# A change to a kernel

A Trainium2 kernel in raw Bass. Each change is traced through the code before it is run; then its result is given, and at the end why.

## The inputs

From the reference program:

~~~python
kernel_name = 'mk_sandwich_d1_jaxref_r8_cf1b76'
~~~

The reference program's inputs, by name, type and shape:

~~~text
L0_attn_x: float32 [16, 256, 256]
L0_attn_W_Q: float32 [16, 256, 128]
L0_attn_W_K: float32 [16, 256, 128]
L0_attn_W_V: float32 [16, 256, 128]
L0_attn_W_O: float32 [16, 128, 256]
L0_attn_b_Q: float32 [16, 128]
L0_attn_b_K: float32 [16, 128]
L0_attn_b_V: float32 [16, 128]
L0_attn_b_O: float32 [256]
L0_ffn_gate_W_packed: int32 [2048, 128]
L0_ffn_gate_scales: float32 [2048, 8]
L0_ffn_up_W_packed: int32 [2048, 128]
L0_ffn_up_scales: float32 [2048, 8]
L0_ffn_down_W_packed: int32 [256, 1024]
L0_ffn_down_scales: float32 [256, 64]
~~~

## The kernel

This version passes the check below. Parts that the changes do not touch are left out, as marked.

~~~python
import concourse.bass as bass
from concourse import mybir
from contextlib import ExitStack
F32 = mybir.dt.float32
F32R = mybir.dt.float32r
I32 = mybir.dt.int32
F16 = mybir.dt.float16
ALU = mybir.AluOpType
ACT = mybir.ActivationFunctionType
P = 128
D = 256
KT = D // P
HEADS = 16
E = 128
SEQ = 256
CHUNK = 512
TT = CHUNK // P
TOKENS = 16 * SEQ
NCH = TOKENS // CHUNK
HG = 4
EPS = 1e-5
MASKED = -100000.0 * float(E) ** 0.5
SCALE = float(E) ** -0.5
MLP = 2048
NT = MLP // P
BLK = 32
PIECES = 3 * NT
GELU_C = 0.7978845608028654
GELU_A = 0.044715
def both(a, b, h):
    return (a, h), (b, h if a == "q" else h + 1)
PAIRS = [both("q", "k", 0), both("q", "k", 1), both("v", "v", 0), both("v", "v", 2),
# ... lines 33 to 39 stand in the diff
def piece_of_step(n):
    c, j = n // HEADS, n % HEADS
    if c and j in W4_SLOTS:
# ... lines 43 to 54 stand in the diff
        self.sem, self.value = sem, value
    def add(self, ins, by=1):
        ins.then_inc(self.sem, by)
        self.value += by
        return self.value
def split_count(kind, h):
    return 1 + [(kind, h) in pair for pair in PAIRS].index(True)
STEPS_ALL = NCH * HEADS
def step_plan(n):
    last = STEPS_ALL - 1
    if n == last:
        return [("gu", 0), ("T", n), ("out", n - 3), ("z", n - 2), ("pT", n - 1), ("gu", 1)]
# ... lines 67 to 72 stand in the diff
    if n > 2:
        plan += [("out", n - 3)]
    if n % HEADS == HEADS - 2:
# ... lines 76 to 85 stand in the diff
        plan = step_plan(n)
        if n > 1 and ("scores", n + 1) in plan:
            plan.remove(("z", n - 2))
            plan.insert(plan.index(("scores", n + 1)) + 1, ("z", n - 2))
        yield from ((n, kind, m) for kind, m in plan)
FULLS = ("q", "k", "v", "z", "xT")
LAST_Z = ("z", STEPS_ALL - 1)
def whole(kind, m):
    return kind == "v" and m % 2 == 1
def full_key(n, kind, m):
    if kind == "xT":
        return (kind, n // HEADS + 1, m)
    if kind == "v":
        return (kind, n // HG, m)
    return (kind, m)
def full_places():
    place = {("xT", 0, 0): 0, ("xT", 0, 1): 1, ("q", 0): 2, ("k", 0): 3}
    gates, late, at = {}, [], len(place)
    for n, kind, m in STEPS:
        if kind == "gu" and m < 2:
            gates[m] = at
            at += 1
        elif kind in FULLS:
            key = full_key(n, kind, m)
            if kind == "z" and n == STEPS_ALL:
                at = place["z", m - 1] + FB
# ... lines 112 to 120 left out
def bank_of(key):
    return PLACE[key] % FB
def nth(key):
    return ORDER[PLACE[key]] + 1
def split(key):
    return SPLITS[PLACE[key]] + 1
def copied(key):
    return COPIES[PLACE[key]] + 1
class Memory:
    def __init__(self, nc, ctx):
        def sb(name, shape, dt=F32):
            return ctx.enter_context(nc.sbuf_tensor(name, shape, dt))
        self.ident = sb("ident", [P, P])
        self.power = sb("power", [P, TT])
# ... lines 135 to 141 left out
        self.w4_all = [big[:, s, :].rearrange("p (n r e) -> p n r e", r=2, e=P) for s in range(2)]
        self.wo_p = [sb(f"wo_{s}", [P, HEADS, D], F32R) for s in ("hi", "lo")]
        self.raw = sb("w_raw", [P, RAW, 2, D])
        self.bias_q = sb("bias_q", [P, HEADS])
        self.bias_k = sb("bias_k", [P, HEADS])
        self.bias_v = sb("bias_v", [P, HEADS])
        self.bias_o = sb("bias_o", [P, D])
        self.x_in = sb("x_in", [P, TT, D])
        self.x_res = sb("x_res", [P, TT, D])
        self.stream = sb("stream", [P, TT, D])
        self.xnT = [sb(f"xnT_{s}", [P, KT, CHUNK], F32R) for s in ("hi", "lo")]
        self.qT = [[sb(f"qT{i}_{s}", [P, 2, P], F32R) for s in ("hi", "lo")] for i in range(2)]
        self.kT = [[sb(f"kT{i}_{s}", [P, CHUNK], F32R) for s in ("hi", "lo")] for i in range(2)]
        self.q_early = [sb(f"q_early{i}", [P, 2, P]) for i in range(2)]
        self.k_early = [sb(f"k_early{i}", [P, 2, P]) for i in range(2)]
        self.v = [sb(f"v_{s}", [P, TT // 2, HG * E], F32R) for s in ("hi", "lo")]
# ... lines 158 to 160 left out
        self.pT = [sb(f"pT_{s}", [P, 2, 2, P], F32R) for s in ("hi", "lo")]
        self.turned = sb("turned", [P, 4, 3, 2, 32])
        self.back = [sb(f"back{i}", [P, 4, 3, 2, 32]) for i in range(2)]
        self.zT = [sb(f"zT_{s}", [P, CHUNK], F32R) for s in ("hi", "lo")]
        self.nmax = [[sb(f"nmax{i}{b}", [P, 2]) for b in range(2)] for i in range(2)]
        self.sums = [sb(f"sums{i}", [P, 4]) for i in range(2)]
        self.rsum = [sb(f"rsum{i}", [P, 4]) for i in range(2)]
# ... lines 168 to 172 left out
        self.stats = sb("stats", [P, TT, 6])
        self.mv = sb("mv", [P, TT, 2])
        self.var_eps = sb("var_eps", [P, TT])
        self.rstd = sb("rstd", [P, TT])
# ... lines 177 to 183 left out
        self.fbank = [bank(f"fbank{i}", [P, 512]) for i in range(FB)]
        self.ubank = [bank(f"ubank{i}", [P, 512]) for i in range(UB)]
        self.obank = [bank(f"obank{i}", [P, 2, D]) for i in range(2)]
        self.gbank = [*(self.fbank[GATES[i] % FB] for i in range(2)), self.fbank[bank_of(LAST_Z)]]
        self.hbank = [self.ubank[(2 * STEPS_ALL - UB + i) % UB] for i in range(3)]
    def parts_of(self, pair):
        (kind, h), _ = pair
# ... lines 191 to 195 left out
class Signals:
    def __init__(self, nc, ctx):
        def sem(name):
            return ctx.enter_context(nc.semaphore(name))
# ... lines 200 to 202 left out
        self.bias = sem("bias_loaded")
        self.const = sem("const_ready")
        self.words = sem("words_loaded")
        self.spread = sem("words_spread")
        self.w4 = sem("w4_dequantised")
        self.w4_hi = sem("w4_hi")
# ... lines 209 to 214 stand in the diff
        self.stored = sem("x1_stored")
        self.var = sem("variance_ready")
        self.rstd = sem("rstd_ready")
        self.xn = sem("xn_ready")
        self.full = sem("full_ready")
        self.hi = sem("full_hi")
        self.lo = sem("full_lo")
        self.late = sem("v_late_copied")
        self.scores = sem("scores_ready")
        self.masked = sem("masked_ready")
        self.exp = sem("exp_ready")
        self.rsum = sem("sums_inverted")
# ... lines 227 to 236 left out
        self.xT = sem("x1nT_ready")
# ... lines 238 to 240 left out
        self.up = sem("up_ready")
        self.sq = sem("square_ready")
        self.arg = sem("tanh_argument_ready")
        self.tanh = sem("tanh_ready")
        self.inter = sem("inter_ready")
        self.iT_hi = sem("inter_hi")
# ... lines 247 to 267 stand in the diff
        return [("down", j)] + ahead
    return ahead + [("down", j)]
MLP_STEPS = [(c, j, kind, m) for c in range(NCH) for j in range(NT) for kind, m in mlp_plan(c, j)]
def slot(n):
    c, m = n // NT, n % NT
    if c == 0 and m < 4:
# ... lines 274 to 305 stand in the diff
        sp.dma_start(mem.words[:], words_v[:, n * P:(n + 1) * P]).then_inc(s.words, 16)
        sp.dma_start(mem.scale[:], scales_v[:, n * P:(n + 1) * P].unsqueeze(1).broadcast_to(
            [P // 16, 16, P])).then_inc(s.words, 16)
    def w4_store(n):
# ... lines 310 to 329 stand in the diff
            bq, bk, bv, bo = biases
# ... lines 331 to 345 stand in the diff
        if done is not None:
# ... lines 347 to 369 stand in the diff
        if c < NCH - 1:
# ... lines 371 to 383 stand in the diff
        if bias is None:
            return act.activation(dst, bank, ACT.Copy)
        return act.activation(dst, bank, ACT.Identity, bias=bias)
    def queries(n, i, bank, bias):
        by_half = bank.rearrange("p (b r e) -> p b r e", r=2, e=P)
        full(n, mem.qT[i][0][:], by_half[:, :, 1, :], bias)
        act.activation(mem.q_early[i][:], by_half[:, :, 0, :], ACT.Identity,
                       bias=bias).then_inc(s.hi, 1)
    def keys(n, i, bank, bias):
        by_half = bank.rearrange("p (b r e) -> p b r e", r=2, e=P)
        full(n, mem.kT[i][0][:], bank, bias)
        act.activation(mem.k_early[i][:], by_half[:, :, 0, :], ACT.Identity,
                       bias=bias).then_inc(s.hi, 1)
    def exps(u, i, b):
        act.wait_ge(s.masked, u + 1)
        pr, nmax, sums = mem.probs[b], mem.nmax[i][b], mem.sums[i][:, 2 * b:2 * b + 2]
        act.activation(pr[:, 0:P], pr[:, 0:P], ACT.Exp, bias=nmax[:, 0:1],
                       scale=-1.0, accum_out=sums[:, 0:1])
        act.activation(pr[:, P:384], pr[:, P:384], ACT.Exp, bias=nmax[:, 1:2],
                       scale=-1.0, accum_out=sums[:, 1:2]).then_inc(s.exp, 1)
    def w4_hi(n):
        act.wait_ge(s.w4, n + 1)
        if n:
            act.wait_ge(s.w4_stored, n * 32)
        act.activation(mem.w4_hi[:], mem.w4[:], ACT.Copy).then_inc(s.w4_hi, 1)
# ... lines 409 to 414 left out
                       scale=GELU_C * GELU_A).then_inc(s.tanh, 1)
    def inter_hi(n, j):
        act.wait_ge(s.inter, n + 1)
        act.activation(mem.iT[j % 4][0], mem.act_v[j % 2], ACT.Copy).then_inc(s.iT_hi, 1)
    def weights_hi(n):
# ... lines 420 to 435 stand in the diff
            key = full_key(n, kind, m)
            count, bank = nth(key), mem.fbank[bank_of(key)][:]
            if kind == "q":
                queries(count, h % 2, bank, mem.bias_q[:, h:h + 1])
            elif kind == "k":
                keys(count, h % 2, bank, mem.bias_k[:, h:h + 1])
                for pair in pairs_of_step(n):
                    weights_hi(pair)
# ... lines 444 to 446 left out
            elif whole(kind, m):
                full(count, mem.v_late[:, m // 2, :], bank).then_inc(s.late, 1)
            elif kind == "v":
                full(count, mem.v[0][:, m // 2, :], bank).then_inc(s.hi, 1)
            elif kind == "z":
                full(count, mem.zT[0][:], bank, mem.bias_v[:, h:h + 1]).then_inc(s.hi, 1)
            else:
                full(count, mem.xnT[0][:, m, :], bank).then_inc(s.hi, 1)
        elif kind == "pT":
            act.wait_ge(s.back, 64 * (m + 1))
            act.activation(mem.pT[0][:].rearrange("p u b (a j) -> p (u b) a j", j=32),
                           mem.back[m % 2][:, :, 0:2].rearrange("p a u b j -> p (u b) a j"),
                           ACT.Copy).then_inc(s.pT_hi, 1)
        elif kind == "scores":
            for b in range(2):
                exps(2 * m + b, h % 2, b)
        elif kind == "gu":
            square(m, m)
            if m:
                inter_hi(m - 1, m - 1)
            tanh(m, m)
    act.wait_ge(s.w4_stored, PIECES * 32)
    act.wait_ge(s.words, PIECES * 32)
    for c, j, kind, m in MLP_STEPS:
        n = c * NT + m
        if kind == "xT":
            for kt in range(KT):
                act.wait_ge(s.xT, c * KT + kt + 1)
                act.activation(mem.xnT[0][:, kt, :], (mem.gbank, mem.hbank)[kt][0][:],
                               ACT.Copy).then_inc(s.xT_hi, 1)
        elif kind == "gu":
# ... lines 478 to 486 stand in the diff
                ins = act.activation(mem.stream[:, 2 * i:2 * i + 2, :], mem.obank[i][:], ACT.Copy)
            ins.then_inc(s.down_used, 1)
def tensor_program(nc, pe, mem, s):
    def three(out, a, b, start, stop, skip=False):
        nc.tensor.matmul(out, a[0], b[0], start=start, stop=False, skip_group_check=skip)
        nc.tensor.matmul(out, a[0], b[1], start=False, stop=False, skip_group_check=skip)
        return nc.tensor.matmul(out, a[1], b[0], start=False, stop=stop, skip_group_check=skip)
    def bank_free(place):
        before = place - FB
        if before in COPIES:
            pe.wait_ge(s.late, COPIES[before] + 1)
        elif before >= 0:
            pe.wait_ge(s.lo, SPLITS[before] + 1)
    def project(bank, h, which):
        for kt in range(KT):
            last = three(bank[:], [p[:, h, which, kt, :] for p in mem.wqk_p],
                         [p[:, kt, :] for p in mem.xnT], kt == 0, kt == KT - 1)
        last.then_inc(s.full, 1)
    def transpose_x(src, kt, bank):
        for t in range(TT):
            last = nc.tensor.transpose(bank[:, t * P:(t + 1) * P], src[:, t, kt:D:KT], mem.ident[:])
        return last
    def scores(u, i, b):
        bank, o = mem.ubank[u % UB], b * SEQ
        nc.tensor.matmul(bank[:, 0:P], mem.q_early[i][:, b, :], mem.k_early[i][:, b, :],
                         start=True, stop=True)
        three(bank[:, P:384], [p[:, b, :] for p in mem.qT[i]],
              [p[:, o:o + SEQ] for p in mem.kT[i]], True, True).then_inc(s.scores, 1)
# ... lines 515 to 540 stand in the diff
            key = full_key(n, kind, m)
            bank = mem.fbank[bank_of(key)]
            bank_free(PLACE[key])
        if kind in ("q", "k"):
            if kind == "q" and m < HEADS:
                pe.wait_ge(s.w_split, split_count("k", m))
            if kind == "q" and h == 0:
                pe.wait_ge(s.lo, split(("xT", m // HEADS, KT - 1)))
# ... lines 549 to 555 stand in the diff
            if m == 0 and c == 0:
                pe.wait_ge(s.w_split, split_count("v", first + HG - 1))
            for kt in range(KT):
                last = three(bank[:].rearrange("p (h e) -> p h e", h=HG),
                             [p[:, kt, m * P:(m + 1) * P] for p in mem.xnT],
                             [p[:, first:first + HG, kt, :] for p in mem.wv_p],
                             kt == 0, kt == KT - 1)
            last.then_inc(s.full, 1)
        elif kind == "scores":
            pe.wait_ge(s.lo, split(("k", m)))
            for b in range(2):
# ... lines 567 to 569 left out
                scores(u, h % 2, b)
        elif kind == "z":
            if m % HG == 0:
                pe.wait_ge(s.lo, split(("v", m // HG, TT - 2)))
                pe.wait_ge(s.late, copied(("v", m // HG, TT - 1)))
            e0 = (m % HG) * E
# ... lines 576 to 584 left out
            last.then_inc(s.full, 1)
        elif kind == "out":
            pe.wait_ge(s.lo, split(("z", m)))
            if h == 0 and m:
                pe.wait_ge(s.out_used, m // HEADS)
            if m < HEADS:
                pe.wait_ge(s.w_split, split_count("o", m))
            for t in range(TT):
                last = three(mem.obank[t // 2][:, t % 2, :],
                             [p[:, t * P:(t + 1) * P] for p in mem.zT],
                             [p[:, h, :] for p in mem.wo_p],
                             h == 0 and t % 2 == 0, h == HEADS - 1, skip=True)
            if h == HEADS - 1:
                last.then_inc(s.out, 1)
        elif kind == "gu":
            if m == 0:
                pe.wait_ge(s.lo, split(("xT", NCH, KT - 1)))
            if m < 2:
                bank_free(GATES[m])
                pe.wait_ge(s.masked, 2 * STEPS_ALL - 2 + m)
            else:
                pe.wait_ge(s.inter, before_in_slot(m) + 1)
            gate_up(m)
    for c, j, kind, m in MLP_STEPS:
# ... lines 609 to 615 stand in the diff
            ahead = c * NT + m
            if ahead == 4:
                pe.wait_ge(s.lo, split(LAST_Z))
                pe.wait_ge(s.masked, 2 * STEPS_ALL)
            elif m == NT:
                pe.wait_ge(s.xT_lo, c * KT + KT)
            else:
                pe.wait_ge(s.inter, before_in_slot(ahead) + 1)
            gate_up(ahead)
        else:
            pe.wait_ge(s.iT_hi, n + 1)
            pe.wait_ge(s.iT_lo, n + 1)
            if m == 0:
                pe.wait_ge(s.out_used, NCH)
                if c:
# ... lines 631 to 641 stand in the diff
    xn, x_in, x_res = mem.stream, mem.x_in, mem.x_res
    def after(ins):
        chain.add(ins)
        dve.wait_ge(s.dve, chain.value)
    def full(n, dst, hi, bank, bias=None):
        dve.wait_ge(s.hi, n)
        if bias is None:
            ins = dve.tensor_tensor(dst, bank, hi.bitcast(F32), ALU.subtract)
        else:
            ins = dve.scalar_tensor_tensor(dst, bank, bias, hi.bitcast(F32), ALU.add, ALU.subtract)
        ins.then_inc(s.lo, 1)
    def queries(n, i, bank, bias):
        full(n, mem.qT[i][1][:], mem.qT[i][0][:],
             bank.rearrange("p (b r e) -> p b r e", r=2, e=P)[:, :, 1, :], bias)
    def mask_scores(u, i, b):
        bank, pr, nmax = mem.ubank[u % UB], mem.probs[b], mem.nmax[i][b]
        dve.wait_ge(s.scores, u + 1)
        if u >= 2:
            dve.wait_ge(s.turned, u - 1)
        for lo, hi, part, mask in ((0, P, 0, mem.mask[:, P:SEQ]), (P, 384, 1, mem.mask[:])):
            last = dve.tensor_tensor_reduce(
                out=pr[:, lo:hi], in0=bank[:, lo:hi], in1=mask, scale=-SCALE, scalar=3.0e38,
# ... lines 664 to 671 stand in the diff
        after(last)
    def moments():
        for t in range(TT):
            last = dve.bn_aggr(mem.mv[:, t, :], mem.stats[:, t, :])
        last.then_inc(s.var, 1)
    def standardise(dst, src, t):
        for i in (t, t + 1):
            last = dve.tensor_scalar(dst[:, i, :], src[:, i, :], mem.mv[:, i, 0:1],
                                     mem.rstd[:, i:i + 1], ALU.subtract, ALU.mult)
        return last
    def finish_x1(part, c):
        if part in (0, 1):
            stats_of(xn, 2 * part)
        elif part == 2:
            moments()
        elif part in (3, 4):
            dve.wait_ge(s.rstd, x1_norm(c))
# ... lines 689 to 707 stand in the diff
    def spread(n):
        dve.wait_ge(s.words, n * 32 + 32)
        if n:
            dve.wait_ge(s.w4, n)
        after(dve.tensor_scalar(mem.spread[:], mem.words[:], 0xF0, 12, ALU.bitwise_and,
                                ALU.logical_shift_left))
        after(dve.scalar_tensor_tensor(mem.spread[:], mem.words[:], 0xF, mem.spread[:],
# ... lines 715 to 717 left out
        after(dve.tensor_scalar(mem.spread[:], mem.spread[:], 0x70007, 9, ALU.bitwise_and,
# ... lines 719 to 723 left out
    def extra(c, j, place):
        for part in X1_AT.get((j, place), ()) if c else ():
            finish_x1(part, c)
        for part in NEXT_AT.get((j, place), ()):
            norm_next_x(part, c)
        piece = piece_of_step(c * HEADS + j)
        if piece is not None and place == ("end" if j % HG == 1 else "sum"):
            spread(piece)
    def argument(n, j):
        dve.wait_ge(s.sq, n + 1)
        dve.scalar_tensor_tensor(mem.th[j % 2], mem.th[j % 2], 1.0 / GELU_A,
                                 mem.gbank[slot(n)][:], ALU.add, ALU.mult).then_inc(s.arg, 1)
    def gated(n, j):
        dve.wait_ge(s.tanh, n + 1)
        act_v = mem.act_v[j % 2]
        after(dve.scalar_tensor_tensor(act_v, mem.th[j % 2], 1.0, mem.gbank[slot(n)][:],
                                       ALU.add, ALU.mult))
# ... lines 741 to 765 stand in the diff
            key = full_key(n, kind, m)
            if whole(kind, m):
                if m == TT - 1:
                    extra(c, j, "end")
                continue
            count, bank = split(key), mem.fbank[bank_of(key)][:]
            if kind == "q":
                queries(count, h % 2, bank, mem.bias_q[:, h:h + 1])
            elif kind == "k":
                full(count, mem.kT[h % 2][1][:], mem.kT[h % 2][0][:], bank, mem.bias_k[:, h:h + 1])
            elif kind == "v":
                full(count, mem.v[1][:, m // 2, :], mem.v[0][:, m // 2, :], bank)
            elif kind == "z":
                full(count, mem.zT[1][:], mem.zT[0][:], bank, mem.bias_v[:, h:h + 1])
                if n < STEPS_ALL - 1:
                    invert_sums(n + 1, (n + 1) % 2)
                    extra(c, j, "sum")
            else:
                full(count, mem.xnT[1][:, m, :], mem.xnT[0][:, m, :], bank)
        elif kind == "T":
# ... lines 786 to 803 left out
        elif kind == "out" and m == STEPS_ALL - 4:
            dve.wait_ge(s.turned, 2 * STEPS_ALL)
            gated(0, 0)
        elif kind == "out" and h == HEADS - 1:
            dve.wait_ge(s.out, m // HEADS + 1)
            for i in range(2):
                last = dve.tensor_tensor(xn[:, 2 * i:2 * i + 2, :], mem.obank[i][:],
                                         mem.bias_o[:].unsqueeze(1).broadcast_to([P, 2, D]),
                                         ALU.add)
            last.then_inc(s.out_used, 1)
            dve.wait_ge(s.out_used, m // HEADS + 1)
    y = mem.stream
    def finish_y(part, c):
        if part in (0, 1):
            if c:
                dve.wait_ge(s.down_used, c)
            stats_of(y, 2 * part)
            if part == 1:
                moments()
        elif part in (2, 3):
            dve.wait_ge(s.rstd, y_norm(c))
            after(standardise(y, y, 2 * (part - 2)))
        else:
            t = 2 * (part - 4)
# ... lines 828 to 841 stand in the diff
        elif part in (2, 3):
            dve.wait_ge(s.rstd, y_next_norm(c))
            last = standardise(x_in, x_in, 2 * (part - 2))
            if part == 3:
                last.then_inc(s.xn, 1)
    def between(c, j):
        if j < 6:
            finish_y(j, c)
        elif 7 <= j < 11 and c < NCH - 1:
            norm_next_y(j - 7, c)
    for c, j, kind, m in MLP_STEPS:
        n = c * NT + m
        if kind == "xT":
            for kt in range(KT):
                dve.wait_ge(s.xT_hi, c * KT + kt + 1)
                dve.tensor_tensor(mem.xnT[1][:, kt, :], (mem.gbank, mem.hbank)[kt][0][:],
                                  mem.xnT[0][:, kt, :].bitcast(F32),
                                  ALU.subtract).then_inc(s.xT_lo, 1)
        elif kind == "gu":
            argument(n, m)
            if n >= 2:
                dve.wait_ge(s.iT_lo, n - 1)
            gated(n, m)
            if c == 0 and m < 9:
                for part in ((0, 1) if m == 4 else (m - 3,)):
# ... lines 867 to 874 stand in the diff
    pool.memset(mem.power[:], -0.5).then_inc(s.const, 1)
    pool.wait_ge(s.pool, 2)
    pool.affine_select(out=mem.ident[:], in_=mem.ident[:], compare_op=ALU.not_equal, fill=1.0,
                       base=0, pattern=[[-1, P]], channel_multiplier=1).then_inc(s.const, 1)
    pool.affine_select(out=mem.mask[:, P:SEQ], in_=mem.mask[:, P:SEQ], compare_op=ALU.is_ge,
                       fill=MASKED, base=0, pattern=[[-1, P]],
                       channel_multiplier=1).then_inc(s.const, 1)
    pool.wait_ge(s.const, 3)
    chain = Tally(s.pool, 2)
    def roots(count):
        pool.wait_ge(s.var, count)
# ... lines 886 to 891 stand in the diff
            pool.wait_ge(s.w4_stored, n * 32)
        pair = mem.spread[:].bitcast(F16).rearrange("p (w r) -> p r w", r=2)
        chain.add(pool.tensor_scalar(mem.scale[:], mem.scale[:], 16384.0, 1.0, ALU.mult, ALU.mult))
        pool.wait_ge(s.pool, chain.value)
        for r in range(2):
            last = pool.tensor_tensor(mem.w4[:, r, :], pair[:, r, :], mem.scale[:], ALU.mult)
        last.then_inc(s.w4, 1)
    def w4_lo(n):
        pool.wait_ge(s.w4_hi, n + 1)
# ... lines 901 to 908 stand in the diff
                last = pool.tensor_scalar(pr[:, lo:hi], pr[:, lo:hi], mem.rsum[i][:, at:at + 1],
                                          1.0, ALU.mult, ALU.mult)
            last.then_inc(s.probs, 1)
    def weights_lo(n):
        pool.wait_ge(s.w_hi, n + 1)
# ... lines 914 to 920 stand in the diff
        pool.wait_ge(s.iT_hi, n + 1)
        hi, lo = mem.iT[j % 4]
        pool.tensor_tensor(lo, mem.act_v[j % 2], hi.bitcast(F32),
                           ALU.subtract).then_inc(s.iT_lo, 1)
    for n, kind, m in STEPS:
        c, j = n // HEADS, n % HEADS
        if kind == "T":
# ... lines 928 to 930 left out
            piece = piece_of_step(n - 1) if n else None
            if piece is not None:
                scaled(piece)
                w4_lo(piece)
            if c and j == X1_ROOTS:
                roots(x1_norm(c))
            if j == NEXT_ROOTS:
                roots(next_norm(c))
        elif kind == "pT":
            pool.wait_ge(s.pT_hi, m + 1)
            hi, lo = mem.pT
            pool.tensor_tensor(lo[:].rearrange("p u b (a j) -> p (u b) a j", j=32),
                               mem.back[m % 2][:, :, 0:2].rearrange("p a u b j -> p (u b) a j"),
                               hi[:].bitcast(F32).rearrange("p u b (a j) -> p (u b) a j", j=32),
                               ALU.subtract).then_inc(s.pT_lo, 1)
        elif kind == "gu" and m:
            inter_lo(m - 1, m - 1)
# ... lines 948 to 959 stand in the diff
    x1 = nc.dram_tensor("x1_scratch", (TOKENS, D), F32, kind="Internal").ap()
    x1_v = x1.rearrange("(t p) d -> p t d", p=P)
    w4_v = [nc.dram_tensor(f"w4_{s}_scratch", (P, PIECES, 2, P), F32, kind="Internal").ap()
            for s in ("hi", "lo")]
    turned_v = nc.dram_tensor("turned_scratch", (2, 4, 32, 4, 192), F32, kind="Internal").ap()
    with ExitStack() as ctx:
        mem, s = Memory(nc, ctx), Signals(nc, ctx)
        block = ctx.enter_context(nc.Block())
        @block.sync
        def _(sp):
            load_program(sp, mem, s, x_v, w_pairs, (bq, bk, bv, bo), words, scales, w4_v, x1_v,
                         turned_v, out_v)
# ... lines 972 to 983 left out
def kernel(**inputs):
# ... lines 985 to 991 left out
    for kind in "qkv":
# ... lines 993 to 996 left out
    def columns(kind):
        gate, up = (given[f"ffn_{m}_{kind}"].reshape(q, P, 2, -1).transpose(3, 0, 2, 1)
# ... lines 999 to 1020 left out
~~~

## The check

Each version is built for the chip and then run in the instruction-level simulator with its race detector on. The run must end, and the outputs must be finite and agree with the reference within bounds. A version can fail by a data race, a semaphore race, a deadlock, NaN or inf, wrong values, a read of memory that it has not written, or a refusal by the build. The simulator fills memory that was never written with NaN and refuses most reads of bytes that still belong to an earlier tile.

## Change 1, to the kernel above

~~~diff
--- before.py
+++ after.py
@@ -33,7 +33,7 @@
          both("q", "k", 2), both("q", "k", 3)]
 for h in range(0, HEADS - HG, HG):
     PAIRS += [both("o", "o", h), both("q", "k", h + 4), both("q", "k", h + 5), both("o", "o", h + 2),
-              both("v", "v", h + 4), both("v", "v", h + 6), both("q", "k", h + 6),
+              both("q", "k", h + 6), both("v", "v", h + 4), both("v", "v", h + 6),
               both("q", "k", h + 7)]
 PAIRS += [both("o", "o", HEADS - HG), both("o", "o", HEADS - 2)]
 FIRST_PAIRS = 4
@@ -43,12 +43,15 @@
         piece = (c - 1) * len(W4_SLOTS) + W4_SLOTS.index(j)
         return piece if piece < PIECES else None
     return None
+def w4_place(unit):
+    q, r = unit // 3, unit % 3
+    return 4 * q + 2 * r if r < 2 else 2 * NT + 2 * q
 def pairs_of_step(n):
     first = FIRST_PAIRS + 2 * n
     return range(first, min(first + 2, len(PAIRS)))
 RAW = 2
 FB, UB = 3, 3
-W4_SLOTS = [1, 3, 5, 7, 9, 11, 13]
+W4_SLOTS = [1, 3, 5, 7, 9, 11, 13, 15]
 X1_ROOTS, NEXT_ROOTS = 6, 13
 class Tally:
     def __init__(self, sem, value=0):
@@ -67,6 +70,9 @@
     if n == last + 1:
         return [("out", n - 3), ("z", n - 2), ("pT", n - 1), ("gu", 2), ("out", n - 2),
                 ("z", n - 1), ("gu", 3), ("out", n - 1)]
+    values = [("v", t) for t in range(TT)]
+    if n == 0:
+        return [("q", 1), ("k", 1), ("scores", 0), *values, ("T", 0), ("scores", 1)]
     plan = [("q", n + 1), ("k", n + 1), ("T", n)]
     if n % HEADS == HEADS - 2:
         plan += [("xT", 0)]
@@ -76,10 +82,8 @@
         plan += [("xT", 1)]
     if n > 1:
         plan += [("z", n - 2)]
-    if n > 0:
-        plan += [("pT", n - 1)]
-    values = [("v", t) for t in range(TT)] if n % HG == 1 else []
-    return plan + (values + [("scores", n + 1)] if n == 1 else [("scores", n + 1)] + values)
+    plan += [("pT", n - 1), ("scores", n + 1)]
+    return plan + values if n > 1 and n % HG == 1 else plan
 STEPS = [(n, kind, m) for n in range(STEPS_ALL + 1) for kind, m in step_plan(n)]
 def vector_steps():
     for n in range(STEPS_ALL + 1):
@@ -209,6 +213,10 @@
         self.w4_lo = sem("w4_lo")
         self.w4_stored = sem("w4_stored")
         self.w4_all = [sem(f"w4_loaded{q}") for q in range(NT // 2)]
+        self.first_x = [sem(f"first_x_loaded{t}") for t in range(TT)]
+        self.first_xn = sem("first_xn_ready")
+        self.first_xT = sem("first_half_xT_ready")
+        self.first_hi = sem("first_half_xT_hi")
         self.x = sem("x_loaded")
         self.xres = sem("x_res_loaded")
         self.res_used = sem("residual_added")
@@ -247,21 +255,25 @@
         self.iT_lo = sem("inter_lo")
         self.down = sem("down_ready")
         self.down_used = sem("down_evacuated")
+        self.last_down = sem("last_down_ready")
+        self.last_y = sem("last_y_ready")
         self.y = sem("y_ready")
         self.yres = sem("y_res_loaded")
         self.y_stored = sem("y_stored")
 def x1_norm(c):
-    return 2 * c + 1
+    return 2 * c + 2
 def next_norm(c):
-    return 2 * c + 2
+    return 2 * c + 3
 def y_norm(c):
-    return 2 * NCH + 2 * c + (1 if c < NCH else 0)
+    return 2 * NCH + 2 * c + (2 if c < NCH else 1)
 def y_next_norm(c):
-    return 2 * NCH + 2 * c + 2
+    return 2 * NCH + 2 * c + 3
 def mlp_plan(c, j):
     ahead = [("gu", j + 2)] if c < NCH - 1 or j + 2 < NT else []
-    if c == 0 and j < 2:
-        ahead = []
+    if c == 0 and j < 3:
+        ahead = [("gu", 4)] if j == 0 else []
+    if c == NCH - 1 and j >= NT - 4:
+        ahead = [("gu", NT - 2), ("gu", NT - 1)] if j == NT - 4 else []
     if j == NT - 3:
         return ahead + ([("xT", 0)] if c < NCH - 1 else []) + [("down", j)]
     if j == NT - 2:
@@ -274,32 +286,49 @@
         return m % 2
     if c == 0:
         return (m - 2) % 3 if m < NT - 2 else m - NT + 3
+    if n == NCH * NT - 1:
+        return 0
     return 1 if m == NT - 1 else m % 3
 def before_in_slot(n):
     return next((i for i in range(n - 1, -1, -1) if slot(i) == slot(n)), None)
 def load_program(sp, mem, s, x_v, w_pairs, biases, words_v, scales_v, w4_v, x1_v, turned_v, out_v):
+    half = TT // 2
     def chunk(view, c):
         return view[:, c * TT:(c + 1) * TT, :]
-    def load_w4(q):
-        last = (6 * q + 5) // 2
-        sp.wait_ge(s.full, nth(("k", (NCH - 1) * HEADS + min(last, HEADS - 1))))
-        if last >= HEADS:
-            sp.wait_ge(s.full, nth(("v", STEPS_ALL // HG - 1, TT - 1)))
-        sp.wait_ge(s.w4_stored, 32 * (6 * q + 6))
+    def part_of(view, c, i):
+        return view[:, c * TT + i * half:c * TT + (i + 1) * half, :]
+    def load_w4(unit):
+        q, r = unit // 3, unit % 3
+        if r < 2:
+            sp.wait_ge(s.full, nth(("k", (NCH - 1) * HEADS + 2 * q + r)))
+        else:
+            sp.wait_ge(s.full, nth(("v", (NCH - 1) * (HEADS // HG) + (2 * q + 1) // HG, TT - 1)))
+        sp.wait_ge(s.w4_stored, 32 * PIECES)
+        at = w4_place(unit)
         for part in range(2):
-            sp.dma_start(mem.w4_all[part][:, 6 * q:6 * q + 6].bitcast(F32),
-                         w4_v[part][:, 6 * q:6 * q + 6]).then_inc(s.w4_all[q], 16)
+            sp.dma_start(mem.w4_all[part][:, at:at + 2].bitcast(F32),
+                         w4_v[part][:, 2 * unit:2 * unit + 2]).then_inc(s.w4_all[q], 16)
     def load_pair(n):
         if n >= RAW:
             sp.wait_ge(s.w_split, n - RAW + 1)
         sp.dma_start(mem.raw[:, n % RAW], w_pairs[n]).then_inc(s.w[n % RAW], 16)
-    def next_x(c, src):
-        sp.wait_ge(s.xn, c + 1)
-        sp.dma_start(mem.x_in[:], src).then_inc(s.x, 16)
-    def finish(c):
-        sp.wait_ge(s.res_used, c * 2)
-        sp.dma_start(chunk(x1_v, c - 1), mem.stream[:]).then_inc(s.stored, 16)
-        sp.dma_start(mem.x_res[:], chunk(x_v, c)).then_inc(s.xres, 16)
+    def next_x(c, i):
+        if c:
+            sp.wait_ge(s.xn, c)
+        else:
+            sp.wait_ge(s.first_xn, TT)
+        if c == NCH - 1:
+            sp.wait_ge(s.stored, 32 * (NCH - 2))
+        src = part_of(x_v, c + 1, i) if c < NCH - 1 else part_of(x1_v, 0, i)
+        sp.dma_start(mem.x_in[:, i * half:(i + 1) * half], src).then_inc(s.x, 16)
+    def store_x1(c, i):
+        sp.wait_ge(s.res_used, (c - 1) * 2 + i + 1)
+        sp.dma_start(part_of(x1_v, c - 1, i),
+                     mem.stream[:, i * half:(i + 1) * half]).then_inc(s.stored, 16)
+    def load_res(c, i):
+        if c:
+            sp.wait_ge(s.res_used, c * 2)
+        sp.dma_start(mem.x_res[:, i * half:(i + 1) * half], part_of(x_v, c, i)).then_inc(s.xres, 16)
     def w4_load(n):
         if n:
             sp.wait_ge(s.w4, n)
@@ -310,20 +339,23 @@
         sp.wait_ge(s.w4_lo, n + 1)
         for part, src in enumerate((mem.w4_hi[:].bitcast(F32), mem.w4[:])):
             sp.dma_start(w4_v[part][:, n:n + 1], src.unsqueeze(1)).then_inc(s.w4_stored, 16)
-    def send_around(n):
+    def send(n):
         i = n % 2
         sp.wait_ge(s.turned, 2 * n + 2)
         if n >= 2:
             sp.wait_ge(s.back, 64 * (n - 1))
         sp.dma_start(turned_v[i].rearrange("a i k c -> (a i) k c"),
                      mem.turned[:].rearrange("p k u b j -> p k (u b j)")).then_inc(s.sent, 16)
+    def fetch(n):
+        i = n % 2
         if n >= 2:
             sp.wait_ge(s.full, nth(("z", n - 2)))
         sp.wait_ge(s.sent, 16 * (n + 1))
         for k in range(4):
             sp.dma_start(mem.back[i][32 * k:32 * k + 32].rearrange("p a u b j -> p a (u b j)"),
                          turned_v[i][:, :, k].rearrange("a i c -> i a c")).then_inc(s.back, 16)
-    sp.dma_start(mem.x_in[:], chunk(x_v, 0)).then_inc(s.x, 16)
+    for t in range(TT):
+        sp.dma_start(mem.x_in[:, t:t + 1], x_v[:, t:t + 1, :]).then_inc(s.first_x[t], 16)
     for n in range(FIRST_PAIRS):
         load_pair(n)
         if n == 1:
@@ -331,15 +363,14 @@
             for dst, src in ((mem.bias_q, bq), (mem.bias_k, bk), (mem.bias_v, bv)):
                 sp.dma_start(dst[:], src[:, :]).then_inc(s.bias, 16)
             sp.dma_start(mem.bias_o[:], bo.partition_broadcast(P)).then_inc(s.bias, 16)
-    sp.dma_start(mem.x_res[:], chunk(x_v, 0)).then_inc(s.xres, 16)
     for n in pairs_of_step(0):
         load_pair(n)
-    next_x(0, chunk(x_v, 1))
     for n in range(STEPS_ALL):
         c, j = n // HEADS, n % HEADS
-        send_around(n)
+        send(n)
         for pair in pairs_of_step(n + 1):
             load_pair(pair)
+        fetch(n)
         if n == HEADS - 1:
             w4_load(0)
         done = piece_of_step(n - 1) if n else None
@@ -347,23 +378,26 @@
             w4_store(done)
             if done + 1 < PIECES:
                 w4_load(done + 1)
-        if c and j == 10:
-            finish(c)
-            if c == 1:
-                sp.wait_ge(s.stored, 16)
-        if j == 14 and 0 < c + 1 < NCH:
-            next_x(c + 1, chunk(x_v, c + 2) if c + 1 < NCH - 1 else chunk(x1_v, 0))
-        if c == NCH - 1:
-            for q in range(NT // 2):
-                if j == min((6 * q + 5) // 2, HEADS - 2) + 1:
-                    load_w4(q)
+        if j in (3, 5):
+            next_x(c, (j - 3) // 2)
+        elif c and j in (11, 13):
+            store_x1(c, (j - 11) // 2)
+        elif j == 15:
+            load_res(c, 0)
+            if c == NCH - 1:
+                load_res(c, 1)
+        elif c and j == 1:
+            load_res(c - 1, 1)
+        if c == NCH - 1 and j >= 2:
+            load_w4(j - 2)
+    for unit in range(HEADS - 2, PIECES // 2):
+        load_w4(unit)
     def finish_y(c):
         sp.wait_ge(s.y, c + 1)
         dst = chunk(out_v, c - 1) if c else chunk(x1_v, NCH - 1)
         sp.dma_start(dst, mem.stream[:]).then_inc(s.y_stored, 16)
-        if c < NCH:
-            sp.dma_start(mem.x_res[:], chunk(x1_v, c)).then_inc(s.yres, 16)
-    sp.wait_ge(s.stored, 16 * (NCH - 1))
+        sp.dma_start(mem.x_res[:], chunk(x1_v, c)).then_inc(s.yres, 16)
+    sp.wait_ge(s.stored, 32 * (NCH - 1))
     for c in range(NCH):
         if c == NCH - 2:
             sp.wait_ge(s.y_stored, 16)
@@ -371,13 +405,16 @@
             if c:
                 sp.wait_ge(s.xT, c * KT)
             else:
-                sp.wait_ge(s.xn, NCH + 1)
+                sp.wait_ge(s.xn, NCH)
             sp.dma_start(mem.x_in[:], chunk(x1_v, c + 1)).then_inc(s.x, 16)
         if c == NCH - 1:
             sp.wait_ge(s.y_stored, 16)
         finish_y(c)
-    finish_y(NCH)
-    sp.wait_ge(s.y_stored, 16 + NCH * 16)
+    for i in range(2):
+        sp.wait_ge(s.last_y, i + 1)
+        sp.dma_start(part_of(out_v, NCH - 1, i),
+                     mem.stream[:, i * half:(i + 1) * half]).then_inc(s.y_stored, 16)
+    sp.wait_ge(s.y_stored, 16 * NCH + 32)
 def scalar_program(act, mem, s):
     def full(n, dst, bank, bias=None):
         act.wait_ge(s.full, n)
@@ -420,16 +457,19 @@
         act.wait_ge(s.w[n % RAW], 16 * (n // RAW + 1))
         act.activation(mem.parts_of(PAIRS[n])[0], mem.raw[:, n % RAW], ACT.Copy).then_inc(s.w_hi, 1)
     weights_hi(0)
+    act.wait_ge(s.first_xT, 1)
+    for kt in range(KT):
+        act.activation(mem.xnT[0][:, kt, 0:SEQ], mem.ubank[kt][:, 0:SEQ],
+                       ACT.Copy).then_inc(s.first_hi, 1)
+    weights_hi(1)
     for kt in range(KT):
         key = ("xT", 0, kt)
-        full(nth(key), mem.xnT[0][:, kt, :], mem.fbank[bank_of(key)][:]).then_inc(s.hi, 1)
+        full(nth(key), mem.xnT[0][:, kt, SEQ:], mem.fbank[bank_of(key)][:, 0:SEQ]).then_inc(s.hi, 1)
     act.wait_ge(s.bias, 64)
-    for kind, part, bias in (("q", queries, mem.bias_q), ("k", keys, mem.bias_k)):
-        part(nth((kind, 0)), 0, mem.fbank[bank_of((kind, 0))][:], bias[:, 0:1])
-    for n in range(1, FIRST_PAIRS):
-        weights_hi(n)
-    for b in range(2):
-        exps(b, 0, b)
+    weights_hi(2)
+    queries(nth(("q", 0)), 0, mem.fbank[bank_of(("q", 0))][:], mem.bias_q[:, 0:1])
+    keys(nth(("k", 0)), 0, mem.fbank[bank_of(("k", 0))][:], mem.bias_k[:, 0:1])
+    weights_hi(3)
     for n, kind, m in STEPS:
         c, j, h = n // HEADS, n % HEADS, m % HEADS
         if kind in FULLS:
@@ -478,9 +518,9 @@
             square(n, m)
             inter_hi(n - 1, m - 1)
             tanh(n, m)
+        elif m == NT - 1 and c == NCH - 1:
+            inter_hi(n, m)
         elif m == NT - 1:
-            if c == NCH - 1:
-                inter_hi(n, m)
             act.wait_ge(s.y_stored, c * 16 + 16)
             act.wait_ge(s.down, c + 1)
             for i in range(2):
@@ -515,26 +555,30 @@
     def gate_up(n):
         i = n % NT
         if n < NT and i % 2 == 0:
-            pe.wait_ge(s.w4_all[i // 2], 32)
+            pe.wait_ge(s.w4_all[i // 2], 96)
         for up, banks in ((0, mem.gbank), (1, mem.hbank)):
             for kt in range(KT):
-                piece = 6 * (i // 2) + 2 * (i % 2) + up
+                piece = w4_place(3 * (i // 2) + i % 2) + up
                 last = three(banks[slot(n)][:], [p[:, piece, kt, :] for p in mem.w4_all],
                              [p[:, kt, :] for p in mem.xnT], kt == 0, kt == KT - 1)
             last.then_inc(s.up if up else s.gate, 1)
     pe.wait_ge(s.const, 3)
-    pe.wait_ge(s.xn, 1)
-    for kt in range(KT):
-        transpose_x(mem.stream, kt, mem.fbank[bank_of(("xT", 0, kt))]).then_inc(s.full, 1)
+    for t in range(TT):
+        pe.wait_ge(s.first_xn, t + 1)
+        for kt in range(KT):
+            bank = mem.ubank[kt] if t < 2 else mem.fbank[bank_of(("xT", 0, kt))]
+            last = nc.tensor.transpose(bank[:, t % 2 * P:(t % 2 + 1) * P],
+                                       mem.stream[:, t, kt:D:KT], mem.ident[:])
+            if t == TT - 1:
+                last.then_inc(s.full, 1)
+        if t == 1:
+            last.then_inc(s.first_xT, 1)
     pe.wait_ge(s.lo, KT)
     pe.wait_ge(s.w_split, split_count("k", 0))
     for m, kind in enumerate("qk"):
         key = (kind, 0)
         bank_free(PLACE[key])
         project(mem.fbank[bank_of(key)], 0, m)
-    pe.wait_ge(s.lo, KT + 2)
-    for b in range(2):
-        scores(b, 0, b)
     for n, kind, m in STEPS:
         c, j, h = n // HEADS, n % HEADS, m % HEADS
         if kind in FULLS:
@@ -549,7 +593,7 @@
             project(bank, h, 0 if kind == "q" else 1)
         elif kind == "xT":
             if m == 0:
-                pe.wait_ge(s.xn, c + 2)
+                pe.wait_ge(s.xn, c + 1)
             transpose_x(mem.stream, m, bank).then_inc(s.full, 1)
         elif kind == "v":
             first = j // HG * HG
@@ -609,7 +653,7 @@
         n = c * NT + m
         if kind == "xT":
             pe.wait_ge(s.inter, c * NT + NT - 3)
-            pe.wait_ge(s.xn, NCH + 2 + c)
+            pe.wait_ge(s.xn, NCH + 1 + c)
             for kt in range(KT):
                 transpose_x(mem.x_in, kt, (mem.gbank, mem.hbank)[kt][0]).then_inc(s.xT, 1)
         elif kind == "gu":
@@ -631,11 +675,13 @@
                     pe.wait_ge(s.down_used, c)
             for t in range(TT):
                 out = mem.obank[t // 2][:, t % 2, :].rearrange("p (h e) -> p h e", e=P)
-                k = 6 * (m // 2) + 4
+                k = w4_place(3 * (m // 2) + 2)
                 last = three(out, [p[:, t * P:(t + 1) * P] for p in mem.iT[m % 4]],
                              [p[:, k:k + 2, m % 2, :] for p in mem.w4_all],
                              m == 0 and t % 2 == 0, m == NT - 1, skip=True)
-            if m == NT - 1:
+                if c == NCH - 1 and m == NT - 1 and t % 2:
+                    last.then_inc(s.last_down, 1)
+            if c < NCH - 1 and m == NT - 1:
                 last.then_inc(s.down, 1)
 def vector_program(dve, mem, s):
     chain = Tally(s.dve)
@@ -664,8 +710,10 @@
                 op0=ALU.add, op1=ALU.min, accum_out=nmax[:, part:part + 1])
         last.then_inc(s.masked, 1)
     def invert_sums(n, i):
-        dve.wait_ge(s.exp, 2 * n + 2)
-        dve.reciprocal(mem.rsum[i][:], mem.sums[i][:]).then_inc(s.rsum, 1)
+        for b in range(2):
+            dve.wait_ge(s.exp, 2 * n + b + 1)
+            dve.reciprocal(mem.rsum[i][:, 2 * b:2 * b + 2],
+                           mem.sums[i][:, 2 * b:2 * b + 2]).then_inc(s.rsum, 1)
     def stats_of(src, t):
         for i in (t, t + 1):
             last = dve.bn_stats(mem.stats[:, i, :], src[:, i, :])
@@ -689,19 +737,19 @@
             after(standardise(xn, xn, 2 * (part - 3)))
         else:
             t = 2 * (part - 5)
-            dve.wait_ge(s.xres, c * 16)
+            dve.wait_ge(s.xres, c * 32)
             dve.tensor_tensor(xn[:, t:t + 2, :], xn[:, t:t + 2, :], x_res[:, t:t + 2, :],
                               ALU.add).then_inc(s.res_used, 1)
     def norm_next_x(part, c):
         if part in (0, 1):
-            dve.wait_ge(s.x, c * 16 + 32)
+            dve.wait_ge(s.x, c * 32 + 32)
             stats_of(x_in, 2 * part)
         elif part == 2:
             moments()
         else:
             dve.wait_ge(s.rstd, next_norm(c))
             if c:
-                dve.wait_ge(s.stored, c * 16)
+                dve.wait_ge(s.stored, c * 32)
             last = standardise(xn, x_in, 2 * (part - 3))
             if part == 4:
                 last.then_inc(s.xn, 1)
@@ -741,25 +789,33 @@
         dve.wait_ge(s.up, n + 1)
         dve.scalar_tensor_tensor(act_v, act_v, 0.5, mem.hbank[slot(n)][:],
                                  ALU.mult, ALU.mult).then_inc(s.inter, 1)
-    dve.wait_ge(s.x, 16)
-    for t in (0, 2):
-        stats_of(x_in, t)
-    moments()
-    dve.wait_ge(s.rstd, 1)
-    for t in (0, 2):
-        last = standardise(xn, x_in, t)
-    last.then_inc(s.xn, 1)
+    def half_moments(i):
+        for t in (2 * i, 2 * i + 1):
+            last = dve.bn_aggr(mem.mv[:, t, :], mem.stats[:, t, :])
+        last.then_inc(s.var, 1)
+    for i in range(2):
+        for t in (2 * i, 2 * i + 1):
+            dve.wait_ge(s.first_x[t], 16)
+            last = dve.bn_stats(mem.stats[:, t, :], x_in[:, t, :])
+        after(last)
+        half_moments(i)
+    for t in range(TT):
+        dve.wait_ge(s.rstd, t // 2 + 1)
+        dve.tensor_scalar(xn[:, t, :], x_in[:, t, :], mem.mv[:, t, 0:1], mem.rstd[:, t:t + 1],
+                          ALU.subtract, ALU.mult).then_inc(s.first_xn, 1)
+    for kt in range(KT):
+        dve.wait_ge(s.first_hi, kt + 1)
+        dve.tensor_tensor(mem.xnT[1][:, kt, 0:SEQ], mem.ubank[kt][:, 0:SEQ],
+                          mem.xnT[0][:, kt, 0:SEQ].bitcast(F32), ALU.subtract)
     for kt in range(KT):
         key = ("xT", 0, kt)
-        full(split(key), mem.xnT[1][:, kt, :], mem.xnT[0][:, kt, :], mem.fbank[bank_of(key)][:])
+        full(split(key), mem.xnT[1][:, kt, SEQ:], mem.xnT[0][:, kt, SEQ:],
+             mem.fbank[bank_of(key)][:, 0:SEQ])
     dve.wait_ge(s.bias, 64)
     queries(split(("q", 0)), 0, mem.fbank[bank_of(("q", 0))][:], mem.bias_q[:, 0:1])
     full(split(("k", 0)), mem.kT[0][1][:], mem.kT[0][0][:], mem.fbank[bank_of(("k", 0))][:],
          mem.bias_k[:, 0:1])
     dve.wait_ge(s.const, 3)
-    for b in range(2):
-        mask_scores(b, 0, b)
-    invert_sums(0, 0)
     for n, kind, m in vector_steps():
         c, j, h = n // HEADS, n % HEADS, m % HEADS
         if kind in FULLS:
@@ -828,14 +884,14 @@
             if c:
                 dve.wait_ge(s.yres, c * 16)
             else:
-                dve.wait_ge(s.xres, NCH * 16)
+                dve.wait_ge(s.xres, NCH * 32)
             last = dve.tensor_tensor(y[:, t:t + 2, :], y[:, t:t + 2, :], x_res[:, t:t + 2, :],
                                      ALU.add)
             if part == 5:
                 last.then_inc(s.y, 1)
     def norm_next_y(part, c):
         if part in (0, 1):
-            dve.wait_ge(s.x, (NCH + 2 + c) * 16)
+            dve.wait_ge(s.x, NCH * 32 + (c + 1) * 16)
             stats_of(x_in, 2 * part)
             if part == 1:
                 moments()
@@ -867,8 +923,23 @@
                     finish_y(part, c)
             else:
                 between(c, j)
-    for part in range(6):
-        finish_y(part, NCH)
+    for i in range(2):
+        dve.wait_ge(s.last_down, i + 1)
+        for t in (2 * i, 2 * i + 1):
+            last = dve.bn_stats(mem.stats[:, t, :], mem.obank[i][:, t % 2, :])
+        after(last)
+        half_moments(i)
+    dve.wait_ge(s.y_stored, NCH * 16)
+    dve.wait_ge(s.yres, NCH * 16)
+    for i in range(2):
+        dve.wait_ge(s.rstd, y_norm(NCH) + i)
+        for t in (2 * i, 2 * i + 1):
+            last = dve.tensor_scalar(y[:, t, :], mem.obank[i][:, t % 2, :], mem.mv[:, t, 0:1],
+                                     mem.rstd[:, t:t + 1], ALU.subtract, ALU.mult)
+        after(last)
+        t = 2 * i
+        dve.tensor_tensor(y[:, t:t + 2, :], y[:, t:t + 2, :], x_res[:, t:t + 2, :],
+                          ALU.add).then_inc(s.last_y, 1)
 def pool_program(pool, mem, s):
     pool.memset(mem.ident[:], 0.0).then_inc(s.pool, 1)
     pool.memset(mem.mask[:], 0.0).then_inc(s.pool, 1)
@@ -886,6 +957,14 @@
         chain.add(pool.tensor_scalar(mem.var_eps[:], mem.mv[:, :, 1], EPS, 1.0, ALU.add, ALU.mult))
         pool.wait_ge(s.pool, chain.value)
         pool.tensor_tensor(mem.rstd[:], mem.var_eps[:], mem.power[:], ALU.pow).then_inc(s.rstd, 1)
+    def half_roots(count, i):
+        pool.wait_ge(s.var, count)
+        tiles = slice(2 * i, 2 * i + 2)
+        chain.add(pool.tensor_scalar(mem.var_eps[:, tiles], mem.mv[:, tiles, 1], EPS, 1.0, ALU.add,
+                                     ALU.mult))
+        pool.wait_ge(s.pool, chain.value)
+        pool.tensor_tensor(mem.rstd[:, tiles], mem.var_eps[:, tiles], mem.power[:, tiles],
+                           ALU.pow).then_inc(s.rstd, 1)
     def scaled(n):
         pool.wait_ge(s.spread, n + 1)
         if n:
@@ -901,8 +980,8 @@
         pool.tensor_tensor(mem.w4[:], mem.w4[:], mem.w4_hi[:].bitcast(F32),
                            ALU.subtract).then_inc(s.w4_lo, 1)
     def normalise(n, i):
-        pool.wait_ge(s.rsum, n + 1)
         for b in range(2):
+            pool.wait_ge(s.rsum, 2 * n + b + 1)
             pr = mem.probs[b]
             for lo, hi, part in ((0, P, 0), (P, 384, 1)):
                 at = 2 * b + part
@@ -914,7 +993,8 @@
         hi, lo = mem.parts_of(PAIRS[n])
         pool.tensor_tensor(lo, mem.raw[:, n % RAW], hi.bitcast(F32),
                            ALU.subtract).then_inc(s.w_split, 1)
-    roots(1)
+    for i in range(2):
+        half_roots(i + 1, i)
     for n in range(FIRST_PAIRS):
         weights_lo(n)
     def inter_lo(n, j):
@@ -948,12 +1028,13 @@
     for c, j, kind, m in MLP_STEPS:
         if kind == "gu":
             inter_lo(c * NT + m - 1, m - 1)
-            if j == (2 if c == 0 else 1):
+            if m == (4 if c == 0 else 3):
                 roots(y_norm(c))
             elif j == 8 and c < NCH - 1:
                 roots(y_next_norm(c))
     inter_lo(NCH * NT - 1, NT - 1)
-    roots(y_norm(NCH))
+    for i in range(2):
+        half_roots(y_norm(NCH) + i, i)
 def block_kernel(nc, x, w_pairs, bq, bk, bv, bo, words, scales, out):
     x_v = x.rearrange("b (t p) d -> p (b t) d", p=P)
     out_v = out.rearrange("b (t p) d -> p (b t) d", p=P)
~~~

### Trace

1. The hunks in order.
 - `PAIRS`: moves `both("q","k",h+6)` ahead of the two v pairs.
 - `w4_place`: new mapping of a unit to a slot of `w4_all`. `W4_SLOTS` gains 15.
 - `step_plan`: a new step 0 with `scores 0` inside; `pT` follows `z`.
 - Signals: `first_x`, `first_xn`, `first_xT`, `first_hi`, `last_down`, `last_y`. Norm counts shift by one.
 - `mlp_plan` and `slot`: the order of gu 4 and of the last two gates; the last gate goes to slot 0.
 - Load program: `load_w4` by unit, half-chunk x, x1 and residual transfers, `send`/`fetch` split.
 - Scalar, tensor, vector and pool programs: prologue by halves in `ubank[0..1]` and `fbank`, `rsum` counted per half, tail by halves from `obank`.

2. PAIRS against use. The loop has h = 0, 4, 8, and each pass yields 8 pairs, so the total is unchanged. Pass h=0 gives indices 6..13: o0, qk4, qk5, o2, qk6, v4, v6, qk7 (the six leading pairs are 0..5). `pairs_of_step(n)` is 4+2n and 5+2n, so step 3 handles pairs 10 and 11, and step 4 pairs 12 and 13. PE's q 6 is in step 5 and v for heads 4..7 is in the same step (n=5). At n=5, `m == 0 and c == 0` waits `split_count("v", 7)`. The pair v6 covers heads 6 and 7 through `both("v","v",6)`, index 12, handled at step 4. Closed.

3. Norm counts. In the prologue `half_roots(1,0)` and `half_roots(2,1)` give `rstd` 1 and 2. `next_norm(0)`=3, `x1_norm(1)`=4, `next_norm(1)`=5. For NCH=8: `next_norm(7)`=17, `y_norm(0)`=18, `y_next_norm(0)`=19, `y_norm(7)`=32. There is no `y_next_norm(7)`, and `y_norm(8)` = 16+16+1 = 33, with 34 for the second half. With `next_norm(7)`=17, `x1_norm(7)`=16, so the series is dense. `y_norm(0)` = 16+0+2 = 18 agrees.

4. `s.xn`. The prologue no longer increments it. Step c's `norm_next_x` gives c+1, hence 8 after chunk 7. PE waits c+1 at xT; `next_x(c)` waits c; the load for y_next waits NCH. PE in the MLP waits NCH+1+c. All shift by one together.

5. `s.x`. `next_x` issues two halves per chunk, 16 each, so chunk c is done at 32c+32; `norm_next_x` waits that. MLP loads add 16 each after 256: c=0 waits 272. `NCH*32+(c+1)*16` = 272. Closed. Does `next_x(c)` overwrite `x_in` while it is read? It waits `xn ≥ c`, or `first_xn ≥ 4` at c=0, which follows the last reads in order on the vector queue. For c=7 the source is x1 chunk 0, and it waits `stored ≥ 192`; stores of chunks 0..5 give 32·6=192. Two increments on one semaphore in flight: store_x1 for chunk 6 is issued at c=7, j=11 and 13, after j=5, so none can contribute. Closed.

6. `stored` and `res_used`. `store_x1(c,i)` waits (c-1)·2+i+1. `load_res(c,0)` at j=15 waits 2c, which covers both additions of chunk c-1. `load_res(c-1,1)` at j=1 of step c waits 2(c-1). `finish_x1` in chunk c waits `xres ≥ 32c`: chunk 0..c-1, both halves, 32 per chunk. At c=7, `load_res(7,0)` and `load_res(7,1)` at j=15 bring the total to 256, matching `NCH*32`. The vector's `norm_next_x` waits `stored ≥ 32c` before overwriting `xn`: at chunk c, the stores of chunks 0..c-1 total 32c. Closed. Does SP at j=11 block the loads the vector needs for its own part 5? Those were issued by j=1 of the same chunk. X1_AT lies in left-out lines, so its j values cannot be read; X1_ROOTS 6 precedes j=11.

7. `words`, pieces. W4_SLOTS has 8 entries over chunks 1..7: 56 ≥ PIECES=48. Piece 47 has c-1=5, index 7: chunk 6, j=15. `w4_store(done)` uses `piece_of_step(n-1)`, so it is issued at chunk 7, j=0, before `load_w4(0)` at j=2, which waits 32·48. Pool's `scaled` runs at T of the next step, again n-1. `extra` for j%4: slots 3, 7, 11, 15 take "sum"; 1, 5, 9, 13 "end". For j=15 "sum" is called under `z` with `n < STEPS_ALL-1`; chunk 6, j=15 is n=111, and `z` is present. Closed.

8. `w4_place`. Units 0..23: unit 3q+r with r<2 goes to 4q+2r, and r=2 goes to 32+2q. Places 0..31 hold gate/up and 32..47 down. Source pieces are 2·unit and 2·unit+1: 6q..6q+1 gate/up of 2q, 6q+2..3 of 2q+1, 6q+4..5 down. PE reads `w4_place(3*(i//2)+i%2)+up`, and for down `w4_place(3*(m//2)+2)`. The mapping is consistent. Each q gets three units of two DMAs, 96, which PE waits in full.
 What does it overwrite? `w4_all` aliases `big`, whose layout lines are left out. The waits read: for head 2q+r, k of chunk 7 done; for r=2, the v of group (2q+1)//4. That fits wqk at [h] with two (which) by two kt by 128, which is 512 floats, 2 pieces of 256 each: place 4q+2r = 2h. The v part with 256 per head: place 32+2q covers heads 2q, 2q+1. This fits exactly. PE completes matmuls in program order, so k's `full` covers q(h).
 At unit 0 k 112 is step 111, already finished. At j=2+u the wait needs k (112+2q+r), a step no later than its index minus one: unit 13 at j=15 needs head 9. No cycle.

9. Prologue PSUM. Transposes for t<2 go to `ubank[kt]`, kt=0,1, columns 0..255; t≥2 to `fbank`. Tiles 2 and 3 fill fbank columns 0..255, which scalar copies to `xnT[...SEQ:]`. `first_xT` rises once at t=1, kt=1, covering both in PE order. Scalar and vector then read `ubank` one after another through `first_hi`. PE's first ubank write is `scores 0` of step 0, units 0 and 1 in ubank 0 and 1, after `s.lo ≥ split(("k",0))`, which follows the vector's ubank reads in queue order. Closed.
 Do the projections read `xnT[1]` first half? PE waits `lo ≥ KT`, which follows in vector order; `lo` completion of a later vector instruction implies the earlier. The scalar copies of the first half precede too.
 Scalar prologue order: `weights_hi(1)` before the fbank copies; `w_hi` order still 0..3. `weights_hi(n)` waits `w` and pool `weights_lo`; pool is past `half_roots`. Raw slot for pair 2 needs `w_split ≥ 1`. `weights_hi(2)` precedes queries, no dependence on queries. Bias DMAs are issued after pair 1. Closed.

10. Order of `var`. The vector increments `var` after half 0, then half 1 immediately. Pool `half_roots` reads only its tiles. `mv` for half 0 is signalled by its own last bn_aggr. `after(last)` guards the stats. `power` is memset by Pool and const ≥ 3 awaited. Closed.

11. Step 0: `q 1, k 1, scores 0, v×4, T 0, scores 1`. PE: place order of keys is q0, k0 then q1 etc. `q 1` bank needs place 4-3=1, fine. Scalar at `k`: runs `pairs_of_step(0)` weights, pairs 4 and 5, and v pairs are among 0..3, so v waits `split_count("v",3)` = within 4. Vector: `k 1`, `scores 0` mask, v, T 0. Before T 0, who inverts the sums of step 0? Formerly the prologue had `invert_sums(0, 0)`, now removed; the printed call sits in `z` with `n+1`, and only when a z is in the plan. Steps 0 and 1 carry no z. The lines of the T and scores branches are left out. The old kernel needed `invert_sums` for 1 and 2 from those lines too, since steps 0 and 1 had no z. Whether they name `m` or `n+1` cannot be read; no fault follows from the printed lines.

12. `rsum` now rises twice per step. `normalise` waits 2n+b+1, and `invert_sums` waits `exp` 2n+b+1, in step with `exps` (u+1).

13. MLP order. c=0: gu 4 at j=0, gu 5 at j=3. Pool's `m == 4` root follows the vector's parts 0 and 1 at m=4, and part 2 comes at m=5. c=7: j=11 gives gu 13, j=12 gives gu 14 and 15. Slots 123..127: m=11 in 2, 12 in 0, 13 in 1, 14 in 2, 15 in 0; `before_in_slot(127)`=124. Does `inter_hi(127)` overwrite iT[3] before down 11? gu 15 follows down 11 on PE. Closed.

14. Tail. `last_down` rises after t=1 and t=3. The vector reads `obank[0]` while PE may write `obank[1]`; each is 2·256·4 = 2 KiB, a separate bank. `y_stored` 128 covers eight stores before `stream` is rewritten, and `yres` 128 the last residual. Final wait 128+32 matches the two half stores.

15. Forecast: a pass. The riskiest new access is the early overwrite of projection weights by `load_w4`, closed by the `full` wait on the same head's k or group's v. The remaining doubt is the unprinted source of the first `invert_sums`.

Verdict before the run: it passes the check (chance of passing: 77 in 100).

### Result

The version passed the check. It also gave the right result on a Trainium2 chip.

## Why change 1 passed

A near version failed with a data race:

~~~text
PsumBankConflict: PSUM bank conflict (core 0): Activation READ(fbank0) and the earlier PE WRITE(fbank0) both use PSUM bank 0, partitions 0-31, and nothing orders them: the earlier instruction is PE instruction #5 and engine Activation is only synchronized with PE instructions through #4.
Prior Instruction I-5180 :  PE Matmult wait:S[first_xn_ready]>=3 out=[dt.float32@fbank0_set+256:[[512, 128], [1, 128]]] in=[dt.float32@ident_set:[[128, 128], [1, 128]], dt.float32@stream_set+512:[[1024, 128], [2, 128]]] start_tensor_calc=True stop_tensor_calc=True is_transpose=True tile_size=(128, 128) tile_position=(0, 0) 
[cut]
~~~

From that version to this one (the hunks that bear on the fault; 3 others are left out):

~~~diff
--- before.py
+++ after.py
@@ -460,10 +460,10 @@
     act.wait_ge(s.first_xT, 1)
     for kt in range(KT):
-        act.activation(mem.xnT[0][:, kt, 0:SEQ], mem.fbank[bank_of(("xT", 0, kt))][:, 0:SEQ],
+        act.activation(mem.xnT[0][:, kt, 0:SEQ], mem.ubank[kt][:, 0:SEQ],
                        ACT.Copy).then_inc(s.first_hi, 1)
     weights_hi(1)
     for kt in range(KT):
         key = ("xT", 0, kt)
-        full(nth(key), mem.xnT[0][:, kt, SEQ:], mem.fbank[bank_of(key)][:, SEQ:]).then_inc(s.hi, 1)
+        full(nth(key), mem.xnT[0][:, kt, SEQ:], mem.fbank[bank_of(key)][:, 0:SEQ]).then_inc(s.hi, 1)
     act.wait_ge(s.bias, 64)
     weights_hi(2)
@@ -567,5 +567,6 @@
         pe.wait_ge(s.first_xn, t + 1)
         for kt in range(KT):
-            last = nc.tensor.transpose(mem.fbank[bank_of(("xT", 0, kt))][:, t * P:(t + 1) * P],
+            bank = mem.ubank[kt] if t < 2 else mem.fbank[bank_of(("xT", 0, kt))]
+            last = nc.tensor.transpose(bank[:, t % 2 * P:(t % 2 + 1) * P],
                                        mem.stream[:, t, kt:D:KT], mem.ident[:])
             if t == TT - 1:
@@ -805,10 +806,10 @@
     for kt in range(KT):
         dve.wait_ge(s.first_hi, kt + 1)
-        dve.tensor_tensor(mem.xnT[1][:, kt, 0:SEQ], mem.fbank[bank_of(("xT", 0, kt))][:, 0:SEQ],
+        dve.tensor_tensor(mem.xnT[1][:, kt, 0:SEQ], mem.ubank[kt][:, 0:SEQ],
                           mem.xnT[0][:, kt, 0:SEQ].bitcast(F32), ALU.subtract)
     for kt in range(KT):
         key = ("xT", 0, kt)
         full(split(key), mem.xnT[1][:, kt, SEQ:], mem.xnT[0][:, kt, SEQ:],
-             mem.fbank[bank_of(key)][:, SEQ:])
+             mem.fbank[bank_of(key)][:, 0:SEQ])
     dve.wait_ge(s.bias, 64)
     queries(split(("q", 0)), 0, mem.fbank[bank_of(("q", 0))][:], mem.bias_q[:, 0:1])
~~~

The change makes the prologue work by halves, so Activation reads tiles 0 and 1 while PE is still transposing tiles 2 and 3. Two engines may not touch one PSUM bank and quadrant at once, whatever the columns; that rule is the Trainium skill's (PSUM page), and the message enforces it.

In this version `bank = mem.ubank[kt] if t < 2 else mem.fbank[bank_of(("xT", 0, kt))]` puts the first half in `ubank[0..1]` and the second in `fbank`. `first_xT` rises at `t == 1`, after the fourth transpose, and that is the last PE write to those ubanks until `scores 0`. That write waits `s.lo` for key `("k", 0)`, behind the vector reads of ubank.

The near version put all four tiles in `fbank`, at columns `t * P`. The message fits exactly: PE #5 is t=2, kt=0 (`first_xn` at 3, `fbank0_set+256`), Activation reads fbank0, and it is synchronised only through #4, which is where `first_xT` fires. The columns were disjoint, yet the bank and partitions 0-31 were shared. The vector reads of the first half moved to ubank likewise.

The trace in hindsight. The forecast was right. Step 9 decided it: it follows `first_xT`, the two ubanks and `s.lo` up to the first later PE write. It does not spell out that the tiles 2 and 3 transposes run during the Activation read, so separate banks are what is needed; step 15 ranked `load_w4` as riskiest instead.

Two details of step 9 are false as written, and neither changes its conclusion. `weights_hi(n)` waits only `s.w`; pool's `weights_lo` enters through the `w_split` wait in `load_pair`, for n ≥ 2. And `scores 0` is not PE's first ubank write but the first after the prologue transposes.

Step 8 fitted the alias of `w4_all` to the projection weights by size, with the layout lines left out. Step 11 left open who inverts the first sums, and step 6 the j values in `X1_AT`. The pass settles these for the simulated run, and the chip gave the right result.

To carry over. When a wait on a whole PSUM tile is split so that one engine reads the finished half while PE still writes the other, check that the halves lie in different banks, since disjoint columns of one bank still conflict.
